# A change to a kernel

A Trainium2 kernel in raw Bass. Each change is traced through the code before it is run; then its result is given, and at the end why.

## The inputs

From the reference program:

~~~python
kernel_name = 'mk_gnn_ffn_d2_gnn_r32_2df3e9'
~~~

The reference program's inputs, by name, type and shape:

~~~text
x: float32 [3125, 256]
src: int32 [53125]
dst: int32 [53125]
edge_weight1: float32 [53125, 1]
L0_gnn_Wq: float32 [256, 256]
L0_gnn_Wk: float32 [256, 256]
L0_gnn_Wv: float32 [256, 256]
L0_gnn_Wp: float32 [256, 256]
L0_gnn_bp: float32 [256]
L0_gnn_ln1_g: float32 [256]
L0_gnn_ln1_b: float32 [256]
L0_gnn_ln2_g: float32 [256]
L0_gnn_ln2_b: float32 [256]
L0_gnn_W1: float32 [256, 1024]
L0_gnn_b1: float32 [1024]
L0_gnn_W2: float32 [1024, 256]
L0_gnn_b2: float32 [256]
L0_ffn_router_w: float32 [8, 256]
L0_ffn_w1: float32 [8, 256, 256]
L0_ffn_b1: float32 [8, 256]
L0_ffn_w2: float32 [8, 256, 256]
L0_ffn_b2: float32 [8, 256]
L1_gnn_W0: float32 [256, 256]
L1_gnn_b0: float32 [256]
L1_gnn_g0: float32 [256]
L1_gnn_beta0: float32 [256]
L1_gnn_W1: float32 [256, 256]
L1_gnn_b1: float32 [256]
L1_gnn_g1: float32 [256]
L1_gnn_beta1: float32 [256]
L1_ffn_Wr: float32 [256, 8]
L1_ffn_br: float32 [8]
L1_ffn_ln_g: float32 [8, 256]
L1_ffn_ln_b: float32 [8, 256]
L1_ffn_W1: float32 [8, 256, 1024]
L1_ffn_b1: float32 [8, 1024]
L1_ffn_W2: float32 [8, 1024, 256]
L1_ffn_b2: float32 [8, 256]
~~~

## The kernel

This version passes the check below. Parts that the changes do not touch are left out, as marked.

~~~python
import math
import numpy as np
import concourse.bass as bass
from concourse import mybir
from contextlib import ExitStack
F32 = mybir.dt.float32
F16 = mybir.dt.float16
I32 = mybir.dt.int32
U16 = mybir.dt.uint16
ALU = mybir.AluOpType
ACT = mybir.ActivationFunctionType
AX = mybir.AxisListType
ALL_MAX = bass.bass_isa.ReduceOp.max
P = 128
N = 3125
D = 256
KD = D // P
NT = -(-N // P)
# ... lines 19 to 21 left out
GT = 2
GTURN = 8
GPACK = 512
HEADS, HD = 8, 32
FFN = 1024
EPS = 1e-5
NEXP, TOPK = 8, 2
BT = 256
# ... lines 30 to 48 left out
C_IDENT = 0
C_IOTA = C_IDENT + P
C_TRI = C_IOTA + P
C_ONES = C_TRI + P
# ... lines 53 to 55 left out
C_RANK = C_TRASH + NT * TOPK
C_TILE1 = C_RANK + NT * NEXP
C_TILER = C_TILE1 + ETP
C_WCOL = C_TILER + ETP
# ... lines 60 to 88 left out
    def __init__(self, eng, sem):
        self.eng, self.sem, self.n = eng, sem, 0
# ... lines 91 to 121 left out
def wait_if(eng, sem, value):
    if not isinstance(value, int) or value > 0:
        eng.wait_ge(sem, value)
# ... lines 125 to 139 left out
def at(i, n=1):
    return bass.ds(i, n)
def column(ap, n):
    return ap[:, at(n)]
def finish_ln(k, tag):
    nc, ST = k["nc"], k["ST"]
    with ExitStack() as s:
        tmp = s.enter_context(nc.sbuf_tensor("ln_tmp" + tag, [P, 5, NT + 1], F32))
        msum, diff, m2, sq, std = (tmp[:, j, :] for j in range(5))
        var = k["VAR"][:]
        step = s.enter_context(nc.semaphore("ln_step" + tag))
        var_ready = s.enter_context(nc.semaphore("ln_var_ready" + tag))
        std_ready = s.enter_context(nc.semaphore("ln_std_ready" + tag))
# ... lines 153 to 166 left out
            link(dve.scalar_tensor_tensor(out=k["NMR"][:], in0=msum, scalar=-0.5, in1=k["RSTD"][:],
                                          op0=ALU.mult, op1=ALU.mult))
# ... lines 169 to 172 left out
def load_and_group(k):
    nc, a, C, ST = k["nc"], k["a"], k["C"], k["ST"]
    TC = ETP // TCH
    ident, ones = C[:, C_IDENT:C_IDENT + P], C[:, C_ONES:C_ONES + P]
    with ExitStack() as s:
        def sb(name, shape, dt=F32):
            return s.enter_context(nc.sbuf_tensor(name, shape, dt))
        def sem(name):
            return s.enter_context(nc.semaphore(name))
# ... lines 182 to 201 left out
        pD = s.enter_context(nc.psum_tensor("p_dst", [TC, TCH, P], F32))
# ... lines 203 to 349 left out
        def sb(name, shape, dt=F32):
            return s.enter_context(nc.sbuf_tensor("adj_" + name, shape, dt))
        def sem(name):
            return s.enter_context(nc.semaphore("adj_" + name))
# ... lines 354 to 491 left out
def normalise(eng, k, out, rows, n):
    return eng.tensor_scalar(out, rows, column(k["RSTD"], n), column(k["NMR"], n), ALU.mult, ALU.add)
# ... lines 494 to 496 left out
    nc, a, C, X, QX = k["nc"], k["a"], k["C"], k["X"], k["QX"]
    finish_ln(k, "0")
    ident = C[:, C_IDENT:C_IDENT + P]
    with ExitStack() as s:
        def sb(name, shape, dt=F32):
            return s.enter_context(nc.sbuf_tensor(name, shape, dt))
        def sem(name):
            return s.enter_context(nc.semaphore(name))
# ... lines 505 to 508 left out
        sq = [sb(f"qk_square{b}", [P, 2 * D]) for b in range(2)]
# ... lines 510 to 512 left out
        pT = [s.enter_context(nc.psum_tensor(f"p_hT{b}", [P, KD, P], F32)) for b in range(2)]
        pQ = [s.enter_context(nc.psum_tensor(f"p_q{b}", [P, 2 * D], F32)) for b in range(2)]
        pKV = [s.enter_context(nc.psum_tensor(f"p_kv{b}", [P, 2 * D], F32)) for b in range(2)]
        w_in, h_ready, turned, hT_ready = sem("w_in"), sem("h_ready"), sem("turned"), sem("hT_ready")
# ... lines 517 to 609 left out
            def turn(n, b):
                pe.wait_ge(h_ready, n + 1)
                wait_if(pe, hT_ready, n - 1)
                for c in range(KD):
                    mm = pe.transpose(pT[b][:, c, :], hs[b][:, c * P:(c + 1) * P], ident)
                mm.then_inc(turned, 1)
# ... lines 616 to 635 left out
def attention_edges(k):
    nc, a, C, QX, ACC = k["nc"], k["a"], k["C"], k["QX"], k["ACC"]
    ident, where = C[:, C_IDENT:C_IDENT + P], k["WHERE"]
    ENG = mybir.EngineType
    RING = GTURN
    with ExitStack() as s:
        def sb(name, shape, dt=F32):
            return s.enter_context(nc.sbuf_tensor(name, shape, dt))
        def sem(name):
            return s.enter_context(nc.semaphore(name))
# ... lines 646 to 656 left out
        pT = [s.enter_context(nc.psum_tensor(f"p_turned{q}", [P, 4, P], F32)) for q in range(2)]
# ... lines 658 to 660 left out
        oh_ready, turned, oht_ready, q_ready = sem("oh_ready"), sem("oh_turned"), sem("oht_ready"), sem("q_ready")
# ... lines 662 to 728 left out
        def _(act):
# ... lines 730 to 744 left out
            def step(u, r, i, first):
# ... lines 746 to 750 left out
                for j in range(GT):
                    ins = act.activation(wv[r % 4][:, j, D:VW], red[q][:, j, :], ACT.Exp, scale=1.0 / math.sqrt(HD),
                                         bias=column(k["BIAS"], t + j))
# ... lines 754 to 764 left out
        def _(pe):
            def turn(u, r, q):
                pe.wait_ge(oh_ready, u + 1)
                wait_if(pe, oht_ready, u - 1)
                for j in range(GT):
                    mm = pe.transpose(pT[q][:, j, :], oh[r][:, j, :], ident)
                mm.then_inc(turned, 1)
# ... lines 772 to 800 left out
def attention_max(k):
    nc, a, C, QX = k["nc"], k["a"], k["C"], k["QX"]
    ident, iota = C[:, C_IDENT:C_IDENT + P], C[:, C_IOTA:C_IOTA + P]
    FAR = 1e30
    with ExitStack() as s:
        def sb(name, shape, dt=F32):
            return s.enter_context(nc.sbuf_tensor("amax_" + name, shape, dt))
        def sem(name):
            return s.enter_context(nc.semaphore("amax_" + name))
# ... lines 810 to 814 left out
        pT = s.enter_context(nc.psum_tensor("amax_p_turned", [P, 4 * P], F32))
# ... lines 816 to 818 left out
        oh_ready, turned, oht_ready, q_ready = sem("oh_ready"), sem("turned"), sem("oht_ready"), sem("q_ready")
# ... lines 820 to 822 left out
        def over_edge_tiles(eng, step_of):
            groups = eng.value_load(k["MAXRUNS"][0:1, 0:1], min_val=1, max_val=NG)
            tiles = eng.value_load(k["MAXRUNS"][0:1, 1:2], min_val=1, max_val=GT)
# ... lines 826 to 889 left out
def attention_out(k):
    nc, a, C, X, ACC, R, ST = k["nc"], k["a"], k["C"], k["X"], k["ACC"], k["R"], k["ST"]
    ident = C[:, C_IDENT:C_IDENT + P]
    with ExitStack() as s:
        def sb(name, shape, dt=F32):
            return s.enter_context(nc.sbuf_tensor(name, shape, dt))
        def sem(name):
            return s.enter_context(nc.semaphore(name))
# ... lines 898 to 901 left out
        part = [sb(f"proj_part{b}", [P, D]) for b in range(2)]
        pT = [s.enter_context(nc.psum_tensor(f"p_attn_turned{b}", [P, 4, P], F32)) for b in range(2)]
        pO = [s.enter_context(nc.psum_tensor(f"p_proj{b}", [P, 4 * P], F32)) for b in range(2)]
        w_in, step_done, o_ready, turned = sem("proj_w_in"), sem("rec_step"), sem("attn_ready"), sem("attn_turned")
# ... lines 906 to 909 left out
        def _(sp):
            sp.dma_start(w[:], a["w_p"]).then_inc(w_in, 16)
            sp.dma_start(bp[:], a["rows0"][:, 0, :]).then_inc(w_in, 16)
        @block.vector
        def _(dve):
# ... lines 915 to 917 left out
            def divide(n, b):
                wait_if(dve, turned, n - 1)
# ... lines 920 to 927 left out
                dve.scalar_tensor_tensor(out=part[b][:].unsqueeze(1), in0=X[:, at(n), :], scalar=column(k["RSTD"], n),
                                         in1=pO[b][:, 0:D].unsqueeze(1), op0=ALU.mult,
                                         op1=ALU.add).then_inc(part_ready, 1)
                dve.wait_ge(part_ready, n + 1)
                dve.scalar_tensor_tensor(out=R[:, at(n), :], in0=part[b][:].unsqueeze(1), scalar=column(k["NMR"], n),
                                         in1=bp[:].unsqueeze(1), op0=ALU.add, op1=ALU.add).then_inc(r_ready, 1)
# ... lines 934 to 937 left out
            dve.wait_ge(w_in, 32)
            over_tiles(dve, step)
        @block.scalar
        def _(act):
            def step(n, b, i, first, last):
                act.wait_ge(turned, n + 1)
                wait_if(act, mm_done, n - 1)
                act.copy(oT[b][:], pT[b][:, 0:KD, :]).then_inc(oT_ready, 1)
            over_tiles(act, step)
        @block.tensor
        def _(pe):
            def turn(n, b):
                pe.wait_ge(o_ready, n + 1)
                wait_if(pe, oT_ready, n - 1)
                for c in range(KD):
                    mm = pe.transpose(pT[b][:, c, :], o[b][:, c * P:(c + 1) * P], ident)
                mm.then_inc(turned, 1)
# ... lines 955 to 963 left out
            pe.wait_ge(w_in, 32)
            over_tiles(pe, step)
def ffn_blocks(k):
    nc, a, C, R, ST = k["nc"], k["a"], k["C"], k["R"], k["ST"]
    ident = C[:, C_IDENT:C_IDENT + P]
# ... lines 969 to 976 left out
    with ExitStack() as s:
        def sb(what, shape, dt=F32):
            return s.enter_context(nc.sbuf_tensor("ffn" + what, shape, dt))
        def sem(what):
            return s.enter_context(nc.semaphore("ffn" + what))
        pack = sb("_weights", [P, SIZE])
        rows = [sb(f"_rows{b}", [P, BR, D]) for b in range(2)]
        tT = [sb(f"_turned{b}", [P, KD, BT]) for b in range(2)]
# ... lines 985 to 987 left out
        pT = s.enter_context(nc.psum_tensor("ffn_p_turned", [P, KD, BT], F32))
        pH = [s.enter_context(nc.psum_tensor(f"ffn_p_hidden{c}", [P, 4 * P], F32)) for c in range(NH)]
        pY = [[s.enter_context(nc.psum_tensor(f"ffn_p_y{b}{r}", [P, 4 * P], F32)) for r in range(BR)]
              for b in range(2)]
        pack_in, gb_in = sem("_pack_in"), sem("_gb_in")
        rows_ready, turned, tT_ready = sem("_rows_ready"), sem("_turned_done"), sem("_tt_ready")
        hidden_done, gelu_done, y_done = sem("_hidden_done"), sem("_gelu_done"), sem("_y_done")
        y_ready, fin, norm, scaled = sem("_y_ready"), sem("_finish"), sem("_norm"), sem("_scaled")
# ... lines 996 to 1001 left out
        def _(dve):
            def prepare(j, b):
# ... lines 1004 to 1009 left out
                dve.tensor_tensor(rows[b][:], rows[b][:], gb[:, 0, :].unsqueeze(1).to_broadcast(wide),
                                  ALU.mult).then_inc(scaled, 1)
                dve.wait_ge(scaled, j + 1)
                dve.tensor_tensor(rows[b][:], rows[b][:], gb[:, 1, :].unsqueeze(1).to_broadcast(wide),
                                  ALU.add).then_inc(rows_ready, 1)
            def copy_turned(j, b):
                dve.wait_ge(turned, j + 1)
                wait_if(dve, hidden_done, HC * (j - 1))
                dve.tensor_copy(tT[b][:], pT[:]).then_inc(tT_ready, 1)
# ... lines 1019 to 1038 left out
        def _(act):
            def step(j, b, i, first, last):
                if not first:
                    act.wait_ge(y_done, j - 1)
                for h in range(HC):
                    act.wait_ge(hidden_done, HC * j + h + 1)
                    act.activation(hid[b][:, h, :], pH[h % NH][:, 0:BT], ACT.Gelu,
                                   bias=pack[:, B1 + h:B1 + h + 1]).then_inc(gelu_done, 1)
# ... lines 1047 to 1049 left out
        def _(pe):
            def turn(j, b):
                pe.wait_ge(rows_ready, j + 1)
                wait_if(pe, tT_ready, j)
                for r in range(BR):
                    for c in range(KD):
                        mm = pe.transpose(pT[:, c, r * P:(r + 1) * P], rows[b][:, r, c * P:(c + 1) * P], ident)
                mm.then_inc(turned, 1)
            def step(j, b, i, first, last):
                pe.wait_ge(tT_ready, j + 1)
                for h in range(HC):
                    c = h % NH
                    wait_if(pe, gelu_done, HC * j + h + 1 - (NH if h >= NH else 0) - (0 if h >= NH else h + 1))
                    for d in range(KD):
                        lo = W1 + d * hidden + h * P
                        mm = pe.matmul(pH[c][:, 0:BT], pack[:, lo:lo + P], tT[b][:, d, :], start=(d == 0),
                                       stop=(d == KD - 1))
                    mm.then_inc(hidden_done, 1)
                if not last:
                    turn(j + 1, 1 - b)
# ... lines 1070 to 1072 left out
                    for r in range(BR):
                        mm = pe.matmul(pY[b][r][:, 0:D], hid[b][:, h, r * P:(r + 1) * P],
                                       pack[:, W2 + h * D:W2 + (h + 1) * D], start=(h == 0), stop=(h == HC - 1))
                mm.then_inc(y_done, 1)
            turn(0, 0)
# ... lines 1078 to 1086 stand in the diff
        self.router = stack.enter_context(nc.sbuf_tensor(tag + "w", [P, KD, NEXP], F32))
        self.tT = [stack.enter_context(nc.sbuf_tensor(f"{tag}turned{b}", [P, KD, P], F32)) for b in range(2)]
        self.pT = [stack.enter_context(nc.psum_tensor(f"{tag}p_turned{b}", [P, 4, P], F32)) for b in range(2)]
        self.pL = stack.enter_context(nc.psum_tensor(tag + "p_raw", [P, 4 * P], F32))
        self.w_in, self.turned, self.tT_ready, self.times_w, self.done = (
            sem("w_in"), sem("turned"), sem("tt_ready"), sem("times_w"), sem("done"))
    def sync(self, sp):
        sp.dma_start(self.router[:], self.k["a"][f"router{self.layer}"]).then_inc(self.w_in, 16)
# ... lines 1095 to 1112 stand in the diff
        for c in range(KD):
            mm = pe.matmul(self.pL[:, NEXP * NT:NEXP * (NT + 1)], ones, self.router[:, c, :], start=(c == 0),
                           stop=(c == KD - 1))
        turn(0)
        for n in range(NT):
            if n + 1 < NT:
                turn(n + 1)
# ... lines 1120 to 1128 stand in the diff
def ffn(k):
    nc, a, X, R, ST = k["nc"], k["a"], k["X"], k["R"], k["ST"]
    finish_ln(k, "1")
    ffn_blocks(k)
    finish_ln(k, "2")
    with ExitStack() as s:
        gb = s.enter_context(nc.sbuf_tensor("ln2_rows", [P, 2, D], F32))
        gb_in, normed = s.enter_context(nc.semaphore("ln2_rows_in")), s.enter_context(nc.semaphore("normed"))
# ... lines 1137 to 1143 stand in the diff
        @block.sync
        def _(sp):
            sp.dma_start(gb[:], a["rows0"][:, 3:5, :]).then_inc(gb_in, 16)
            logits.sync(sp)
        @block.tensor
        def _(pe):
            logits.tensor(pe, x_ready)
        @block.scalar
        def _(act):
            for c, part in chunks_:
                for n in range(part.start, part.stop):
                    ins = act.activation(R[:, n, :], R[:, n, :], ACT.Identity, bias=k["NMR"][:, n:n + 1],
                                         scale=k["RSTD"][:, n:n + 1])
                ins.then_inc(normed, 1)
                if c:
                    logits.scalar(act, chunks_[c - 1][1])
            logits.scalar(act, chunks_[-1][1])
# ... lines 1161 to 1168 left out
        def _(dve):
            link = Chain(dve, step_done)
            dve.wait_ge(gb_in, 16)
            for c, part in chunks_:
                dve.wait_ge(normed, c + 1)
                link(dve.tensor_tensor(R[:, part, :], R[:, part, :], gb[:, 0:1, :].to_broadcast(wide(part)), ALU.mult))
                dve.wait_ge(b_added, c + 1)
                dve.tensor_tensor(X[:, part, :], X[:, part, :], R[:, part, :], ALU.add).then_inc(x_ready, 1)
                dve.wait_ge(x_ready, c + 1)
# ... lines 1178 to 1180 left out
def moe_route(k, layer):
# ... lines 1182 to 1185 left out
    with ExitStack() as s:
        def sb(name, shape, dt=F32):
            return s.enter_context(nc.sbuf_tensor(tag + name, shape, dt))
        def sem(name):
            return s.enter_context(nc.semaphore(tag + name))
        rbias = sb("b", [P, NT * NEXP])
        lg, prob, cand, hit1, hit2 = (sb(n, byexp) for n in ("logits", "prob", "cand", "hit1", "hit2"))
        top = sb("top", [P, NT])
        m1, m2, rank, wsum = (sb(n, [P, NT]) for n in ("first", "second", "rank", "wsum"))
        member, cum, slot = sb("member", bytok), k["RUN"], sb("slot", byexp)
        before = sb("before", bytok)
# ... lines 1197 to 1202 left out
        w_in, step_done = sem("w_in"), sem("step")
# ... lines 1204 to 1207 left out
        def _(sp):
            if layer == 1:
                sp.dma_start(rbias[:], a["rbias1"]).then_inc(w_in, 16)
        @block.vector
        def _(dve):
# ... lines 1213 to 1221 left out
            if layer == 1:
                dve.wait_ge(w_in, 16)
# ... lines 1224 to 1228 left out
            dve.tensor_tensor(lg[:], lg[:], wide(top[:]), ALU.subtract).then_inc(diff_ready, 1)
# ... lines 1230 to 1282 left out
        def _(pe):
# ... lines 1284 to 1286 left out
            pe.matmul(pTot[:, 0:NEXP * NT], ones, members, start=True, stop=True).then_inc(sums_ready, 1)
def second_ln(k):
    nc = k["nc"]
    with ExitStack() as s:
        std = s.enter_context(nc.sbuf_tensor("std2", [P, NT + 1], F32))
        std_ready, step = s.enter_context(nc.semaphore("std2_ready")), s.enter_context(nc.semaphore("ln2_step"))
        block = s.enter_context(nc.Block())
        @block.scalar
        def _(act):
            act.activation(std[:], k["RSTD2"][:], ACT.Sqrt, bias=k["EPSC"][:, 0:1]).then_inc(std_ready, 1)
        @block.vector
        def _(dve):
            link = Chain(dve, step)
            dve.wait_ge(std_ready, 1)
# ... lines 1301 to 1303 left out
class Order:
    def __init__(self, k, stack, tag, p_keys, p_rows):
        nc = k["nc"]
        self.k, self.p_keys, self.p_rows = k, p_keys, p_rows
        def sb(name, shape, dt=F32):
            return stack.enter_context(nc.sbuf_tensor(tag + name, shape, dt))
        self.limit, self.cut = sb("limit", [P, 1]), sb("cut", [P, 2, NEXP])
        self.edge, self.seen, self.count = sb("edge", [P, 2]), sb("seen", [P, 2, NEXP * NT]), sb("count", [P, 2])
        self.under, self.expert, self.past = sb("under", [P, NEXP - 1]), sb("expert", [P, 1]), sb("past", [P, 1])
        self.tiles, self.group_i, self.group = sb("tiles", [P, 2]), sb("group_i", [P, 1], I32), sb("group", [P, 1])
        self.key, self.diag, self.less = sb("key", [P, 1]), sb("key_diag", [P, P]), sb("less", [P, NB])
        self.pos, self.hit, self.word = sb("pos", [P, 1]), sb("pos_onehot", [P, NB]), sb("word", [P, 1])
        self.first, self.by = sb("first_tile", [1, NB]), sb("needed_by", [1, NGRP, NB])
        self.need, self.need_i = sb("need", [1, NGRP]), sb("need_i", [1, NGRP], I32)
        self.step, self.diag_ready, self.keys_ready, self.hit_ready, self.rows_done, self.ready = (
            stack.enter_context(nc.semaphore(tag + what)) for what in
            ("step", "diag_ready", "keys_ready", "hit_ready", "rows_done", "ready"))
    def vector(self, dve):
        k, C = self.k, self.k["C"]
        link = Chain(dve, self.step)
        pid, ident = C[:, C_WCOL:C_WCOL + 1], C[:, C_IDENT:C_IDENT + P]
# ... lines 1325 to 1328 left out
        link(dve.scalar_tensor_tensor(out=self.cut[:, 1, :], in0=self.cut[:, 0, :], scalar=-float(BT), in1=ends,
                                      op0=ALU.add, op1=ALU.min))
# ... lines 1331 to 1338 left out
        link(dve.scalar_tensor_tensor(out=self.tiles[:], in0=self.expert[:, 0:1].to_broadcast([P, 2]), scalar=-float(NT),
                                      in1=self.count[:], op0=ALU.mult, op1=ALU.add))
        link(dve.tensor_scalar(self.tiles[:], self.tiles[:], 0.0, float(NT - 1), ALU.max, ALU.min))
        link(dve.tensor_scalar(self.key[:], self.tiles[:, 0:1], float(P), pid, ALU.mult, ALU.add))
        link(dve.scalar_tensor_tensor(out=self.key[:], in0=self.past[:], scalar=float(64 * P), in1=self.key[:],
                                      op0=ALU.mult, op1=ALU.add))
        dve.tensor_scalar(self.diag[:], ident, self.key[:, 0:1], None, ALU.mult).then_inc(self.diag_ready, 1)
        link(dve.scalar_tensor_tensor(out=self.tiles[:, 1:2], in0=self.past[:], scalar=float(P), in1=self.tiles[:, 1:2],
                                      op0=ALU.mult, op1=ALU.add))
# ... lines 1348 to 1351 left out
        link(dve.scalar_tensor_tensor(out=self.word[:], in0=self.expert[:], scalar=64.0, in1=pid, op0=ALU.mult,
                                      op1=ALU.add))
# ... lines 1354 to 1383 left out
def experts(k, layer):
    nc, a, C, X, ST = k["nc"], k["a"], k["C"], k["X"], k["ST"]
    ident = C[:, C_IDENT:C_IDENT + P]
    hidden, affine, name, tag = (D, FFN)[layer], layer == 1, f"experts{layer}", f"experts{layer}_"
# ... lines 1388 to 1393 left out
    RING = 8
    with ExitStack() as s:
        def sb(what, shape, dt=F32):
            return s.enter_context(nc.sbuf_tensor(tag + what, shape, dt))
        def sem(what):
            return s.enter_context(nc.semaphore(tag + what))
        pack = k["PACK"] = [sb(f"pack{b}", [P, SIZE]) for b in range(2)]
        pack_in = k["PACK_IN"] = [sem(f"pack_in{b}") for b in range(2)]
        normed = sb("normed", [P, NT, D]) if layer else k["R"][:, 0:NT, :]
# ... lines 1403 to 1405 left out
        tT = [sb(f"turned{b}", [P, KD, BT]) for b in range(2)]
# ... lines 1407 to 1411 left out
        pT = s.enter_context(nc.psum_tensor(tag + "p_turned", [P, KD, BT], F32))
        pH = [s.enter_context(nc.psum_tensor(f"{tag}p_hidden{c}", [P, 4 * P], F32)) for c in range(NH)]
        pY = [[s.enter_context(nc.psum_tensor(f"{tag}p_y{b}{r}", [P, 4 * P], F32)) for r in range(BR)]
              for b in range(2)]
        rows_in = [sem(f"rows_in{b}") for b in range(2)]
        turned, tT_ready = sem("turned_done"), sem("tt_ready")
# ... lines 1418 to 1420 left out
        slots_ready, first_done, x_ready, stored = sem("slots_ready"), sem("first_done"), sem("x_ready"), sem("stored")
# ... lines 1422 to 1424 left out
        order = Order(k, s, tag, pY[1][0], pY[1][1])
        normed_ready, landed = sem("normed_ready"), sem("landed")
        rstd, nmr = (k["RSTD2"], k["NMR2"]) if layer else (k["RSTD"], k["NMR"])
# ... lines 1428 to 1435 left out
        def _(sp):
# ... lines 1437 to 1480 left out
            if layer:
                whole = N // P
                for lo in range(0, whole, 6):
                    hi = min(lo + 6, whole)
                    sp.wait_ge(x_ready, hi)
                    sp.dma_start(a["out"][lo * P:hi * P, :].rearrange("(t p) d -> p t d", p=P),
                                 X[:, lo:hi, :]).then_inc(stored, 16)
                sp.wait_ge(x_ready, NT)
# ... lines 1489 to 1491 left out
        def _(pool):
            for n in range(NT):
                pool.wait_ge(normed_ready, n + 1)
                for j in range(TOPK):
                    pool.indirect_dma_start(a["slots_in"], bass.IndirectOffsetOnAxis(ap=k["SLOT"][:, n, j:j + 1], axis=0),
                                            normed[:, n, :], None).then_inc(scattered[n // GN], 16)
# ... lines 1498 to 1503 left out
            pool.wait_ge(order.ready, 1)
            if not layer:
                pool.tensor_tensor(normed[:], normed[:], X[:, 0:NT, :], ALU.add).then_inc(residual, 1)
# ... lines 1507 to 1518 left out
        def _(dve):
            def copy_turned(j, b):
                dve.wait_ge(turned, j + 1)
# ... lines 1522 to 1529 left out
                ins.then_inc(tT_ready, 1)
# ... lines 1531 to 1546 left out
            def add_second(n):
                dve.wait_ge(first_done, n + 1)
                dve.scalar_tensor_tensor(out=X[:, n, :], in0=back[:, n, 1, :], scalar=k["W12"][:, n, 1:2],
                                         in1=sums[n % RING][:], op0=ALU.mult, op1=ALU.add).then_inc(x_ready, 1)
            def spread_of(n):
                dve.wait_ge(x_ready, n + 1)
# ... lines 1553 to 1573 left out
        def _(act):
            def copy_weights(j, b):
                _, e = block_of(nc, mybir.EngineType.Activation, k, j)
                act.copy(pack[b][:, 0:G], every[:, at(e), :].squeeze(1)).then_inc(copied, 1)
            def step(j, b, i, first, last):
# ... lines 1579 to 1584 left out
                for h in range(HC):
                    act.wait_ge(hidden_done, HC * j + h + 1)
                    act.activation(hid[b][:, h, :], pH[h % NH][:, 0:BT], ACT.Gelu,
                                   bias=pack[b][:, B1 + h:B1 + h + 1]).then_inc(gelu_done, 1)
            act.activation(warm[:], k["EPSC"][:], ACT.Gelu)
            if not layer:
                act.wait_ge(order.ready, 1)
                act.wait_ge(every_in, 16 * NEXP)
# ... lines 1593 to 1595 left out
        def _(pe):
            def turn(j, b):
                pe.wait_ge(rows_in[b], 16 * (half[0] + 1))
                wait_if(pe, tT_ready, j)
                for r in range(BR):
                    for c in range(KD):
                        mm = pe.transpose(pT[:, c, r * P:(r + 1) * P], rows[b][:, r, c * P:(c + 1) * P], ident)
                mm.then_inc(turned, 1)
            def step(j, b, i, first, last):
# ... lines 1605 to 1609 left out
                pe.wait_ge(tT_ready, j + 1)
                for h in range(HC):
                    c = h % NH
                    wait_if(pe, gelu_done, HC * j + h + 1 - (NH if h >= NH else 0) - (0 if h >= NH else h + 1))
                    for d in range(KD):
                        lo = W1 + d * hidden + h * P
# ... lines 1616 to 1631 left out
def moe(k, layer):
    nc = k["nc"]
    with ExitStack() as s:
        for name, shape, dt in (("W12", [P, NT, TOPK], F32), ("SLOT", [P, NT, TOPK], I32),
                                ("CSLOT", [P, NT, TOPK], I32), ("EPAIRS", [1, 1], I32), ("RUN", [P, NEXP, NT], F32),
                                ("ENDS", [P, NEXP + 1], F32), ("ADJ", [P, NEXP], F32), ("BINC", [P, NEXP], F32),
# ... lines 1638 to 1644 left out
        if layer == 0:
            finish_ln(k, "4")
def gnn_layer(k, layer):
    nc, a, C, X, R, ST = k["nc"], k["a"], k["C"], k["X"], k["R"], k["ST"]
    ident, ones = C[:, C_IDENT:C_IDENT + P], C[:, C_ONES:C_ONES + P]
# ... lines 1650 to 1655 stand in the diff
            def sb(name, shape, dt=F32):
                return s.enter_context(nc.sbuf_tensor(tag + name, shape, dt))
            def sem(name):
                return s.enter_context(nc.semaphore(tag + name))
            w, y = sb("w", [P, KD, D]), sb("y", [P, NT, D])
            z = [sb(f"z{b}", [P, D]) for b in range(2)]
            zT = [sb(f"z_turned{b}", [P, KD, P]) for b in range(2)]
            raw = [sb(f"counts{r}", [P, 2, QS], U16) for r in range(RING)]
            wide = [sb(f"counts_wide{b}", [P, HS]) for b in range(2)]
            total = [sb(f"column_sums{h}", [P, HS]) for h in range(2)] if layer == 0 else None
            pB = [s.enter_context(nc.psum_tensor(f"{tag}p{b}", [P, 4 * P], F32)) for b in range(8)]
            w_in, raw_in = sem("w_in"), [sem(f"counts_in{r}") for r in range(RING)]
            wide_ready, wide_used, summed = sem("counts_ready"), sem("counts_used"), sem("summed")
            z_ready, turned, zT_ready = sem("z_ready"), sem("turned"), sem("zt_ready")
# ... lines 1670 to 1676 stand in the diff
                bank = 6 if j < 2 else (j - 2) // 2
                return pB[bank], j % 2 * D, bank
            pT, pY, pD = pB[6], pB[7], pB[7]
            def by_four(eng, h, step_of):
                with eng.Fori(0, NT // 4) as i:
                    for c in range(4):
                        step_of(NT * h + 4 * i + c, 4 * i + c, (NT * h + c) % RING, (NT * h + c) % 2, False)
                step_of(NT * h + NT - 1, NT - 1, (NT * h + NT - 1) % RING, (NT * h + NT - 1) % 2, True)
            @block.sync
            def _(sp):
                sp.dma_start(w[:], a[f"w_g{layer}"]).then_inc(w_in, 16)
                sp.dma_start(brows[:], a[f"rows_g{layer}"]).then_inc(w_in, 16)
# ... lines 1689 to 1699 left out
            def _(act):
                act.sem_inc(wide_ready, RING)
# ... lines 1702 to 1704 left out
                def widen(g, r, b, turn):
                    act.wait_ge(raw_in[r], turn)
                    act.wait_ge(wide_used, g + 1)
                    if layer == 0:
                        act.wait_ge(summed, g + 1)
                    act.copy(wide[b][:], raw[r][:].rearrange("p q s -> p (q s)")).then_inc(wide_ready, 1)
                def copy_turned(n, b):
                    act.wait_ge(turned, n + 1)
                    wait_if(act, y_done, n - 1)
                    act.copy(zT[b][:], pT[:, 0:D].rearrange("p (c t) -> p c t", c=KD)).then_inc(zT_ready, 1)
                copy_turned(0, 0)
                copy_turned(1, 1)
                widen(0, 0, 0, 64)
                widen(1, 1, 1, 64)
                copy_turned(2, 0)
                with act.Fori(0, (NT - 5) // 4) as i:
                    for c in range(4):
                        g = 4 * i + c + 2
                        widen(g, (c + 2) % RING, c % 2, 64 * (i + (c + 2) // RING + 1))
                        copy_turned(g + 1, (c + 1) % 2)
                for g in range(NT - 3, NT):
# ... lines 1726 to 1736 stand in the diff
                def make_z(n, b):
                    wait_if(dve, turned, n - 1)
                    if layer == 0:
                        normalise(dve, k, z[b][:].unsqueeze(1), X[:, at(n), :], n).then_inc(z_ready, 1)
                    else:
                        dve.tensor_copy(z[b][:].unsqueeze(1), R[:, at(n), :]).then_inc(z_ready, 1)
                def take_y(n):
                    dve.wait_ge(y_done, n + 1)
                    dve.tensor_copy(y[:, at(n), :], pY[:, 0:D].unsqueeze(1)).then_inc(y_ready, 1)
                def add_up(g, h, b):
                    if layer == 0:
                        dve.wait_ge(wide_ready, g + 1 + RING)
                        dve.wait_ge(summed, g + 2)
                        dve.tensor_tensor(total[h][:], total[h][:], wide[b][:], ALU.add).then_inc(summed, 1)
                def take_half(h):
                    lo, count = HALVES[h]
                    if layer == 0:
                        deg = k["INVDEG"][:, lo:lo + count]
                        dve.wait_ge(deg_done, h + 1)
                        link(dve.tensor_scalar(deg, pD[:, 0:count], 1.0, None, ALU.max))
                        link(dve.reciprocal(deg, deg))
                    dve.wait_ge(wide_used, NT * (h + 1) + 2)
                    def spread_of(j):
                        dve.wait_ge(r_ready, h * HALVES[0][1] + j + 1)
                        dve.bn_stats(ST[:, lo + j, :], R[:, lo + j, :])
                    dve.wait_ge(biased, NT)
                    for j in range(count):
                        bank, off, _ = slot_of(h, j)
                        dve.scalar_tensor_tensor(out=R[:, lo + j, :], in0=bank[:, off:off + D],
                                                 scalar=k["INVDEG"][:, lo + j:lo + j + 1], in1=R[:, lo + j, :],
                                                 op0=ALU.mult, op1=ALU.add).then_inc(r_ready, 1)
                        if j:
# ... lines 1769 to 1775 left out
                with dve.Fori(0, (NT - 3) // 2) as i:
                    for c in range(2):
                        n = 2 * i + c
                        take_y(n + 1)
                        make_z(n + 3, (c + 1) % 2)
                        add_up(n, 0, c)
                for n in range(NT - 3, NT):
                    if n + 1 < NT:
# ... lines 1784 to 1794 stand in the diff
                if layer == 0:
                    for h in range(2):
                        pool.memset(total[h][:], 0.0).then_inc(cleared, 1)
                pool.wait_ge(w_in, 32)
                with pool.Fori(0, NT) as n:
                    pool.wait_ge(y_ready, n + 1)
                    pool.wait_ge(z_ready, n + 1)
                    pool.tensor_tensor(R[:, at(n), :], y[:, at(n), :], brows[:, 0:1, :], ALU.add).then_inc(biased, 1)
            @block.tensor
            def _(pe):
                def turn(n, b):
                    pe.wait_ge(z_ready, n + 1)
                    wait_if(pe, zT_ready, n)
                    for c in range(KD):
                        mm = pe.transpose(pT[:, c * P:(c + 1) * P], z[b][:, c * P:(c + 1) * P], ident)
                    mm.then_inc(turned, 1)
                def times_w(n, b):
                    pe.wait_ge(zT_ready, n + 1)
                    wait_if(pe, y_ready, n)
                    for c in range(KD):
                        mm = pe.matmul(pY[:, 0:D], zT[b][:, c, :], w[:, c, :], start=(c == 0), stop=(c == KD - 1))
                    mm.then_inc(y_done, 1)
                def sum_up(g, n, h, b, first, last):
                    pe.wait_ge(wide_ready, g + 1 + RING)
                    if h == 0:
                        pe.wait_ge(y_ready, n + 1)
                    for j in range(HALVES[h][1]):
                        bank, off, index = slot_of(h, j)
                        if first and h and off == 0 and index < 6:
                            pe.wait_ge(r_ready, 2 * index + 2)
# ... lines 1825 to 1834 left out
                def step_of(n, h, b, first, last):
                    if h == 0:
                        if not isinstance(n, int) or n + 1 < NT:
                            times_w(n + 1, (1 - b))
                        if not isinstance(n, int) or n + 2 < NT:
                            turn(n + 2, b)
                    sum_up(NT * h + n, n, h, (b + NT * h) % 2, first, last)
                turn(0, 0)
                turn(1, 1)
                pe.wait_ge(w_in, 32)
                times_w(0, 0)
                for h in range(2):
                    step_of(0, h, 0, True, False)
                    with pe.Fori(0, (NT - 3) // 2) as i:
# ... lines 1849 to 1851 left out
                    step_of(NT - 1, h, 0, False, True)
                    degrees(h)
        finish_ln(k, f"_gnn{layer}")
        with ExitStack() as s:
            def sem(name):
# ... lines 1857 to 1864 stand in the diff
                def _(sp):
                    logits.sync(sp)
# ... lines 1867 to 1873 stand in the diff
                    dve.wait_ge(silu_done, c + 1)
                    dve.tensor_tensor(X[:, part, :], X[:, part, :], R[:, part, :], ALU.add).then_inc(x_ready, 1)
                    dve.wait_ge(x_ready, c + 1)
                    for n in range(part.start, part.stop):
# ... lines 1878 to 1887 stand in the diff
                if layer == 1:
                    add_chunk(*chunks_[-1])
            @block.scalar
            def _(act):
                def normed_chunk(part):
                    for n in range(part.start, part.stop):
# ... lines 1894 to 1909 stand in the diff
SCRATCH = [("groups", (NG,), I32), ("adj", (NW, NQ, WD, QS), U16), ("kv", (NT * P, KVW), F32), ("slots_in", (NSLOT + 2 * BT, D), F32), ("slots_out", (NSLOT + 2 * BT, D), F32)]
def chunks(w):
    r, c = w.shape
    return np.ascontiguousarray(w.reshape(r // P, P, c).transpose(1, 0, 2))
def spread(row):
# ... lines 1915 to 1917 left out
def expert_packs(w1, b1, g, b, w2, b2):
    out = []
    for e in range(len(w1)):
        out.append(np.concatenate([chunks(w1[e]).reshape(P, -1), chunks(w2[e]).reshape(P, -1), cols(b1[e]),
                                   cols(g[e]), cols(b[e]), spread(b2[e])], axis=1))
    return np.stack(out)
def layout(inputs):
# ... lines 1925 to 1930 left out
    return {
# ... lines 1932 to 1940 left out
        "rbias1": spread(np.tile(i["L1_ffn_br"], NT)),
# ... lines 1942 to 2005 left out
~~~

## The check

Each version is built for the chip and then run in the instruction-level simulator with its race detector on. The run must end, and the outputs must be finite and agree with the reference within bounds. A version can fail by a data race, a semaphore race, a deadlock, NaN or inf, wrong values, a read of memory that it has not written, or a refusal by the build. The simulator fills memory that was never written with NaN and refuses most reads of bytes that still belong to an earlier tile.

## Change 1, to the kernel above

~~~diff
--- before.py
+++ after.py
@@ -1078,9 +1078,9 @@
             pe.wait_ge(pack_in, 16)
             over_tiles(pe, step, BLOCKS)
 class Logits:
-    def __init__(self, k, stack, layer, chunks_):
+    def __init__(self, k, stack, layer, chunks_, tiles):
         nc = k["nc"]
-        self.k, self.layer, self.chunks = k, layer, chunks_
+        self.k, self.layer, self.chunks, self.tiles = k, layer, chunks_, tiles
         tag = f"logits{layer}_"
         def sem(name):
             return stack.enter_context(nc.semaphore(tag + name))
@@ -1095,18 +1095,20 @@
     def tensor(self, pe, x_ready):
         X, C = self.k["X"], self.k["C"]
         ident, ones = C[:, C_IDENT:C_IDENT + P], C[:, C_ONES:C_ONES + P]
-        def turn(n):
+        def turn(p):
+            n = self.tiles[p]
             for c, part in self.chunks:
                 if n == part.start:
                     pe.wait_ge(x_ready, c + 1)
-            wait_if(pe, self.tT_ready, n - 1)
+            wait_if(pe, self.tT_ready, p - 1)
             for c in range(KD):
-                mm = pe.transpose(self.pT[n % 2][:, c, :], X[:, n, c * P:(c + 1) * P], ident)
+                mm = pe.transpose(self.pT[p % 2][:, c, :], X[:, n, c * P:(c + 1) * P], ident)
             mm.then_inc(self.turned, 1)
-        def times_w(n):
-            pe.wait_ge(self.tT_ready, n + 1)
+        def times_w(p):
+            n = self.tiles[p]
+            pe.wait_ge(self.tT_ready, p + 1)
             for c in range(KD):
-                mm = pe.matmul(self.pL[:, NEXP * n:NEXP * (n + 1)], self.tT[n % 2][:, c, :], self.router[:, c, :],
+                mm = pe.matmul(self.pL[:, NEXP * n:NEXP * (n + 1)], self.tT[p % 2][:, c, :], self.router[:, c, :],
                                start=(c == 0), stop=(c == KD - 1))
             mm.then_inc(self.times_w, 1)
         pe.wait_ge(self.w_in, 16)
@@ -1120,9 +1122,10 @@
             times_w(n)
     def scalar(self, act, part):
         for n in range(part.start, part.stop):
-            act.wait_ge(self.turned, n + 1)
-            wait_if(act, self.times_w, n - 1)
-            act.copy(self.tT[n % 2][:], self.pT[n % 2][:, 0:KD, :]).then_inc(self.tT_ready, 1)
+            p = self.tiles.index(n)
+            act.wait_ge(self.turned, p + 1)
+            wait_if(act, self.times_w, p - 1)
+            act.copy(self.tT[p % 2][:], self.pT[p % 2][:, 0:KD, :]).then_inc(self.tT_ready, 1)
     def finish(self, act):
         act.wait_ge(self.times_w, NT)
         act.copy(self.k["RAW"][:].rearrange("p t e -> p (t e)"), self.pL[:, 0:NEXP * (NT + 1)])
@@ -1137,7 +1140,7 @@
         step_done, x_ready = s.enter_context(nc.semaphore("ffn_step")), s.enter_context(nc.semaphore("ffn_x_ready"))
         b_added = s.enter_context(nc.semaphore("ln2_b_added"))
         chunks_ = [(c, slice(lo, hi)) for c, (lo, hi) in enumerate(((0, 6), (6, 12), (12, 17), (17, 22), (22, NT)))]
-        logits = Logits(k, s, 0, chunks_)
+        logits = Logits(k, s, 0, chunks_, list(range(NT)))
         block = s.enter_context(nc.Block())
         def wide(part):
             return [P, part.stop - part.start, D]
@@ -1650,6 +1653,9 @@
     tag = f"gnn{layer}_"
     HALVES = ((HS // P, NT - HS // P), (0, HS // P))
     RING = 4
+    FIRST, EARLY = HALVES[0]
+    AHEAD, TURNS = 4, (NT - 5) // 4
+    PAIRS = EARLY // 2
     with ExitStack() as outer:
         brows = outer.enter_context(nc.sbuf_tensor(tag + "brows", [P, 3, D], F32))
         with ExitStack() as s:
@@ -1670,7 +1676,13 @@
             y_done, y_ready = sem("y_done"), sem("y_ready")
             deg_done, r_ready, step = sem("deg_done"), sem("r_ready"), sem("step")
             cleared, biased = sem("sums_cleared"), sem("bias_added")
+            small = sb("ln_small", [P, 5, EARLY])
+            var_ready, std_ready = sem("early_var"), sem("early_std")
+            normed, scaled, shifted = sem("early_normed"), sem("early_scaled"), sem("early_shifted")
+            silu_done, x_ready = sem("early_silu"), sem("early_x")
             block = s.enter_context(nc.Block())
+            def pair(p, n=2):
+                return at(FIRST + 2 * p, n)
             def slot_of(h, j):
                 if h == 0:
                     return pB[j // 2], j % 2 * D, j // 2
@@ -1726,11 +1738,23 @@
                     widen(g, g % RING, g % 2, 64 * (g // RING + 1))
                     if g + 1 < NT:
                         copy_turned(g + 1, (g + 1) % 2)
-                with act.Fori(0, NT // 4) as i:
+                def silu(p):
+                    act.wait_ge(shifted, p + 1)
+                    act.activation(R[:, pair(p), :], R[:, pair(p), :], ACT.Silu).then_inc(silu_done, 1)
+                for g in range(NT, NT + AHEAD):
+                    widen(g, g % RING, g % 2, 64 * (g // RING + 1))
+                act.wait_ge(var_ready, 1)
+                act.activation(small[:, 4, :], k["VAR"][:, FIRST:FIRST + EARLY], ACT.Sqrt,
+                               bias=k["EPSC"][:, 0:1]).then_inc(std_ready, 1)
+                with act.Fori(0, TURNS) as i:
                     for c in range(4):
-                        g = NT + 4 * i + c
-                        widen(g, (NT + c) % RING, (NT + c) % 2, 64 * (i + (NT + c) // RING + 1))
+                        g = NT + AHEAD + c
+                        widen(g + 4 * i, g % RING, g % 2, 64 * (i + g // RING + 1))
+                        if c == 2:
+                            silu(i)
                 widen(2 * NT - 1, (2 * NT - 1) % RING, (2 * NT - 1) % 2, 64 * ((2 * NT - 1) // RING + 1))
+                for p in range(TURNS, PAIRS):
+                    silu(p)
             @block.vector
             def _(dve):
                 link = Chain(dve, step)
@@ -1784,11 +1808,58 @@
                         take_y(n + 1)
                     add_up(n, 0, n % 2)
                 take_half(0)
-                if layer == 0:
-                    with dve.Fori(0, NT // 2) as i:
-                        for c in range(2):
-                            add_up(NT + 2 * i + c, 1, (NT + c) % 2)
-                    add_up(2 * NT - 1, 1, 1)
+                def early_variance():
+                    st = ST[:, FIRST:FIRST + EARLY, :]
+                    msum, diff, m2, sq = (small[:, j, :] for j in range(4))
+                    link(dve.tensor_tensor(msum, st[:, :, 1], st[:, :, 4], ALU.add))
+                    link(dve.tensor_tensor(diff, st[:, :, 1], st[:, :, 4], ALU.subtract))
+                    link(dve.tensor_tensor(m2, st[:, :, 2], st[:, :, 5], ALU.add))
+                    link(dve.tensor_tensor(sq, diff, diff, ALU.mult))
+                    link(dve.tensor_scalar(m2, m2, 1.0 / D, None, ALU.mult))
+                    dve.scalar_tensor_tensor(out=k["VAR"][:, FIRST:FIRST + EARLY], in0=sq, scalar=0.25, in1=m2,
+                                             op0=ALU.mult, op1=ALU.add).then_inc(var_ready, 1)
+                def early_factors():
+                    rstd = k["RSTD"][:, FIRST:FIRST + EARLY]
+                    dve.wait_ge(std_ready, 1)
+                    link(dve.reciprocal(rstd, small[:, 4, :]))
+                    link(dve.scalar_tensor_tensor(out=k["NMR"][:, FIRST:FIRST + EARLY], in0=small[:, 0, :],
+                                                  scalar=-0.5, in1=rstd, op0=ALU.mult, op1=ALU.mult))
+                def affine(p):
+                    for r in range(2):
+                        tile = R[:, at(FIRST + 2 * p + r), :]
+                        normalise(dve, k, tile, tile, FIRST + 2 * p + r).then_inc(normed, 1)
+                    dve.wait_ge(normed, 2 * p + 2)
+                    wide_rows = [P, 2, D]
+                    dve.tensor_tensor(R[:, pair(p), :], R[:, pair(p), :], brows[:, 1:2, :].to_broadcast(wide_rows),
+                                      ALU.mult).then_inc(scaled, 1)
+                    dve.wait_ge(scaled, p + 1)
+                    dve.tensor_tensor(R[:, pair(p), :], R[:, pair(p), :], brows[:, 2:3, :].to_broadcast(wide_rows),
+                                      ALU.add).then_inc(shifted, 1)
+                def add_to_x(p):
+                    dve.wait_ge(silu_done, p + 1)
+                    dve.tensor_tensor(X[:, pair(p), :], X[:, pair(p), :], R[:, pair(p), :], ALU.add).then_inc(x_ready, 1)
+                    dve.wait_ge(x_ready, p + 1)
+                    for r in range(2):
+                        dve.bn_stats(ST[:, at(FIRST + 2 * p + r), :], X[:, at(FIRST + 2 * p + r), :])
+                early_variance()
+                dve.wait_ge(w_in, 32)
+                for g in range(NT, NT + AHEAD):
+                    add_up(g, 1, g % 2)
+                early_factors()
+                with dve.Fori(0, TURNS) as i:
+                    for c in range(4):
+                        if c == 3 and layer == 1:
+                            add_to_x(i)
+                        g = NT + AHEAD + c
+                        add_up(g + 4 * i, 1, g % 2)
+                        if c == 0:
+                            affine(i)
+                for p in range(TURNS, PAIRS):
+                    affine(p)
+                add_up(2 * NT - 1, 1, 1)
+                if layer == 1:
+                    for p in range(TURNS, PAIRS):
+                        add_to_x(p)
                 take_half(1)
             @block.gpsimd
             def _(pool):
@@ -1857,8 +1928,10 @@
                 return s.enter_context(nc.semaphore(tag + name))
             normed, scaled, shifted, silu_done = sem("normed"), sem("scaled"), sem("shifted"), sem("silu_done")
             x_ready = sem("x_ready")
-            chunks_ = [(c, slice(5 * c, 5 * c + 5)) for c in range(NT // 5)]
-            logits = Logits(k, s, 1, chunks_) if layer == 1 else None
+            late = HALVES[1][1]
+            chunks_ = [(c, slice(lo, hi)) for c, (lo, hi) in enumerate(((0, 5), (5, 9), (9, late)))]
+            order = list(range(late, NT)) + list(range(late))
+            logits = Logits(k, s, 1, chunks_, order) if layer == 1 else None
             block = s.enter_context(nc.Block())
             if layer == 1:
                 @block.sync
@@ -1867,7 +1940,6 @@
                 @block.tensor
                 def _(pe):
                     logits.tensor(pe, x_ready)
-            CH = 5
             @block.vector
             def _(dve):
                 def add_chunk(c, part):
@@ -1878,10 +1950,11 @@
                         dve.bn_stats(ST[:, n, :], X[:, n, :])
                 for c, part in chunks_:
                     dve.wait_ge(normed, c + 1)
-                    dve.tensor_tensor(R[:, part, :], R[:, part, :], brows[:, 1:2, :].to_broadcast([P, CH, D]),
+                    wide_rows = [P, part.stop - part.start, D]
+                    dve.tensor_tensor(R[:, part, :], R[:, part, :], brows[:, 1:2, :].to_broadcast(wide_rows),
                                       ALU.mult).then_inc(scaled, 1)
                     dve.wait_ge(scaled, c + 1)
-                    dve.tensor_tensor(R[:, part, :], R[:, part, :], brows[:, 2:3, :].to_broadcast([P, CH, D]),
+                    dve.tensor_tensor(R[:, part, :], R[:, part, :], brows[:, 2:3, :].to_broadcast(wide_rows),
                                       ALU.add).then_inc(shifted, 1)
                     if layer == 1 and c:
                         add_chunk(*chunks_[c - 1])
@@ -1894,16 +1967,25 @@
                         ins = act.activation(R[:, n, :], R[:, n, :], ACT.Identity, bias=k["NMR"][:, n:n + 1],
                                              scale=k["RSTD"][:, n:n + 1])
                     ins.then_inc(normed, 1)
-                normed_chunk(chunks_[0][1])
-                for c, part in chunks_:
-                    if c + 1 < len(chunks_):
-                        normed_chunk(chunks_[c + 1][1])
+                def turned_early(lo, hi):
+                    if layer == 1:
+                        logits.scalar(act, slice(late + lo, late + hi))
+                def silu_chunk(c, part):
                     act.wait_ge(shifted, c + 1)
                     act.activation(R[:, part, :], R[:, part, :], ACT.Silu).then_inc(silu_done, 1)
-                    if layer == 1 and c:
-                        logits.scalar(act, chunks_[c - 1][1])
+                normed_chunk(chunks_[0][1])
+                turned_early(0, 2)
+                normed_chunk(chunks_[1][1])
+                turned_early(2, 4)
+                silu_chunk(*chunks_[0])
+                normed_chunk(chunks_[2][1])
+                turned_early(4, 8)
+                silu_chunk(*chunks_[1])
+                turned_early(8, EARLY)
+                silu_chunk(*chunks_[2])
                 if layer == 1:
-                    logits.scalar(act, chunks_[-1][1])
+                    for _, part in chunks_:
+                        logits.scalar(act, part)
                     logits.finish(act)
         if layer == 1:
             finish_ln(k, "5")
~~~

### Trace

**Step 1. The diff, hunk by hunk.**
- `Logits` takes `tiles`. `turn`, `times_w` and `scalar` count a position `p` for semaphores and parity (`pT[p % 2]`, `tT[p % 2]`), and a tile `n` for `X` and `pL` columns.
- `ffn` passes `list(range(NT))`.
- `gnn_layer` gets `FIRST, EARLY, AHEAD, TURNS, PAIRS`, the buffer `small` and eight `early_*` semaphores.
- ScalarE, second half: four `widen`, a Sqrt, a loop with `silu(i)`, the last `widen`, the tail `silu`.
- VectorE, after `take_half(0)`: `early_variance`, four `add_up`, `early_factors`, a loop with `affine` and `add_to_x`, then tails.
- Second block: chunks (0,5), (5,9), (9,late), order late tiles first, and new ScalarE sequencing.

**Step 2. Constants.** NT = ceil(3125/128) = 25. `slot_of` offers 12 slots in banks 0..5 for h=0 and 14 for h=1. HS itself is left out. The split that fits a count of 25 and the old waits is 13 and 12, so FIRST=13, EARLY=12, PAIRS=6, TURNS=20//4=5. Pairs cover 13..24. `small` costs 5*12*4 = 240 bytes per partition. In the second block late=13, and 13..24 plus 0..12 is all 25 tiles.

**Step 3. `widen` counts.** First come g=25..28. In the loop at i=0, g=29,30,31,32; at i=2, 37..40; at i=4, 45..48; then 49. The raw turn is `64 * (i + g // RING + 1)`. For i=2, base 30: 64*(2+7+1)=640, and real g=38 gives 64*(9+1)=640. Slot and parity are unchanged because 4i is a multiple of 4. The counts agree.

**Step 4. Can the two engines block each other?** ScalarE issues widen 25..28, then waits `var_ready`. VectorE increments that before its `add_up`, so the wait is met. In layer 0 `widen(g)` waits `summed >= g + 1`, which means add_up(g-2), because `add_up(g)` itself waits g+2. widen(28) needs add_up(26), which VectorE runs before `early_factors`. VectorE then waits `std_ready`, which follows widen(28).
Trip i=0: widen 29,30,31, `silu(0)`, widen 32. VectorE: add_up 29, affine(0), add_up 30,31, `add_to_x(0)` in layer 1, add_up 32. `silu(0)` needs `shifted >= 1`, from affine(0), which needs only widen 29. In layer 1 `add_to_x(0)` needs silu(0). No cycle exists. Trip i=4 has the same form with 45..48. At the tail affine(5) comes before add_up(49), widen(49) needs add_up(47), and silu(5) needs affine(5). All are met.

**Step 5. Factors and overwrites.** Layer 0's `make_z` reads RSTD and NMR of tiles 13..24. Does the reciprocal overwrite them too early? VectorE's `take_y(24)` waits `y_done`, which follows PE's wait for `z_ready`, so the reads are over. `small[:, 4]` is written by ScalarE before `std_ready`. `small[:, 0]` was linked. RSTD and NMR are linked before `affine`. `brows` is guarded by `dve.wait_ge(w_in, 32)`. Pool's writes of R are closed by `dve.wait_ge(biased, NT)`.

**Step 6. `affine` and `add_to_x`.** Two normalises bring `normed` to 2p+2, which is waited. `scaled` p+1 is waited, `shifted` releases Silu, and `silu_done` releases the residual. `x_ready` is waited before `bn_stats`. Each read after write has its semaphore. Layer 0 leaves X alone, and the `finish_ln` after the block recomputes the factors.

**Step 7. What does `early_variance` read, and who wrote it?** Its first instruction is `link(dve.tensor_tensor(msum, st[:, :, 1], st[:, :, 4], ALU.add))`, with `st = ST[:, 13:25, :]`. The writer is `spread_of`:
`dve.wait_ge(r_ready, ...)` then `dve.bn_stats(ST[:, lo + j, :], R[:, lo + j, :])`.
That printed statement has no `then_inc`. The wait before it covers R, not ST. For count=12 the last `bn_stats` writes ST[:, 24, :] on the same engine, after the last `r_ready` increment, so no semaphore value shows that it has completed.
Between the two, `early_variance` has only Python slices and no wait. Formerly ST was read in `finish_ln`, after the block ended, so the missing increment was harmless. Now the reader follows in the same stream.

**Step 8. Does queue order close this?** The Trainium skill's VectorE page says the pipeline DRAIN does not make a same-engine read after write safe, and that stale values were measured between two consecutive ops without a semaphore. The code follows this elsewhere: `part_ready`, `scaled`, `x_ready` and every `link` have a wait before the dependent read. `Chain`'s body is left out. In this block a wait inside it could count only instructions passed to it, and neither this `bn_stats` nor anything printed between it and the read is passed. The lines ending `take_half` are also left out; a wait there could not name the printed increment-free instruction, though another later instruction might be present. Nothing printed orders the pair.

**Step 9. Logits in the new order.** Positions 0..11 are tiles 13..24, whose X was finished in the previous block; none equals a chunk start 0, 5 or 9. Position 12 is tile 0 and waits `x_ready >= 1`. PE runs turn(12) before times_w(11), so it stops with `times_w` at 11. ScalarE at p=11 needs turned 12 and `times_w >= 10`; both are met, so it reaches `silu_chunk(2)`. VectorE's add of chunk 0 needs only silu 0. Tiles 5 and 9 wait for 2 and 3. For p=2 `tT[0]` is reused after times_w 1. `pL` groups still finish one at a time on PE.

**Step 10. Second block chunks.** normed 1, normed 2, silu 1, normed 3, silu 2, silu 3 on ScalarE match VectorE's order. Broadcast widths 5, 4 and 4 follow `part`. ScalarE's in-place Silu follows `shifted`.

**Step 11. Weighing.** Counts, wakeups and the logits permutation hold. The one open place is the read of ST[:, 24, :] in `early_variance` directly behind an unsignalled `bn_stats` on VectorE. It is met in the first GNN layer on every schedule, as a same-engine read after write that no semaphore orders. The forecast is a data race report on ST; the residual doubt rests on the unseen end of `take_half`.

Verdict before the run: it fails with a data race (chance of passing: 27 in 100).

### Result

The version failed with a data race.

~~~text
RaceCondition: Single-core race (core 0)
READ(ST_kept) without proper synchronization with prior op WRITE(ST_kept) which is DVE instruction #2428, but this READ is only synchronized with DVE instructions through #2427.
Prior Instruction I-8174 : DVE BNStats wait:S[gnn0_r_ready]>=11 out=[dt.float32@ST_kept_set+138:[[156, 128], [1, 6]]] in=[dt.float32@R_kept_set+5888:[[6656, 128], [1, 256]]] 
Current Instruction I-8177 : DVE TensorTensor out=[dt.float32@gnn0_ln_small_set:[[60, 128], [1, 12]]] in=[dt.float32@ST_kept_set+79:[[156, 128], [6, 12]], dt.float32@ST_kept_set+82:[[156, 128], [6, 12]]] op=AluOpType.add  update:S[gnn0_step]++1
~~~

## Trying a fix

Step 7 found it. ST_kept+138 is 23*6, and r_ready>=11 is j=10: tile 23, where the step named tile 24. Both statistics end unsignalled. The gnn0_ln_small read is covered only through #2427. The repair must signal each bn_stats and wait for 12.

~~~diff
--- before.py
+++ after.py
@@ -1681,4 +1681,5 @@
             normed, scaled, shifted = sem("early_normed"), sem("early_scaled"), sem("early_shifted")
             silu_done, x_ready = sem("early_silu"), sem("early_x")
+            stats_ready = sem("early_stats")
             block = s.enter_context(nc.Block())
             def pair(p, n=2):
@@ -1783,5 +1784,5 @@
                     def spread_of(j):
                         dve.wait_ge(r_ready, h * HALVES[0][1] + j + 1)
-                        dve.bn_stats(ST[:, lo + j, :], R[:, lo + j, :])
+                        dve.bn_stats(ST[:, lo + j, :], R[:, lo + j, :]).then_inc(stats_ready, 1)
                     dve.wait_ge(biased, NT)
                     for j in range(count):
@@ -1810,4 +1811,5 @@
                 take_half(0)
                 def early_variance():
+                    dve.wait_ge(stats_ready, EARLY)
                     st = ST[:, FIRST:FIRST + EARLY, :]
                     msum, diff, m2, sq = (small[:, j, :] for j in range(4))
~~~

The wait for EARLY, 12, counts every first-half bn_stats, so all reads of ST in `early_variance` follow tiles 13 to 24. The 13 increments of take_half(1) come later on the same engine, after that wait. The patch adds one semaphore. The left-out end of take_half likely calls spread_of once per tile; fewer calls would deadlock. A fault in the loops or in the new logits order may still be hidden, but steps 3 to 10 found none. Chance of passing: 84 in 100.

The patched version passed the check.

The pass confirms that an increment on each `bn_stats` and a wait for 12 close the race, and that the guess at the left-out end of `take_half`, one `spread_of` per tile, held; the patched version was not run on a chip. This cures the fault: the first sum needs all twelve tiles, so no overlap or part of the change is given up. "The gnn0_ln_small read" is misnamed: `out=[dt.float32@gnn0_ln_small_set` is that instruction's output, and it reads ST. "The repair must signal each bn_stats" is too strict: an increment on the last `bn_stats` alone, with a wait for it, would cover the earlier ones of the same engine. Passing each `bn_stats` to `link` would likely order them too, though the body of `Chain` is left out.

## Why change 1 failed

A wait orders the compute instructions whose increments it counts and the compute instructions that come before them on the same engine. The last `r_ready` wait therefore reaches #2427 and covers the statistics before it, but not the `bn_stats` of tiles 23 and 24 that follow. A wait on a writer's input does not cover the writer's output, even on one engine. The check applies this rule, and the Trainium skill's VectorE page agrees that the DRAIN does not make a same-engine read after write safe.

On the chip, tile 24's write is likely adjacent to the read, the kind of pair that page measured stale, so harm is likely. Before the change, `finish_ln` read ST only after the block had ended.

The trace in hindsight. The forecast was right, and step 7 decided it.

Step 11 is false in "The one open place is the read of ST[:, 24, :]": tile 23 is open too. Step 1 miscounts in "eight `early_*` semaphores": the diff adds seven (`early_var`, `early_std`, `early_normed`, `early_scaled`, `early_shifted`, `early_silu`, `early_x`), which changes nothing in the verdict.

Step 2 inferred 13 and 12 with HS left out, and the message's offset and count confirm it. Step 8's doubt, a possible wait in the left-out end of `take_half` or in `Chain`, is settled by the report.

The patched version keeps the other new code of steps 3 to 6, 9 and 10, and its pass supports what those steps concluded.

To carry over. When a reader moves from after a block into the same VectorE stream as its writer, check that the writer, or a later compute instruction of its engine, increments a semaphore and that the reader waits for that increment, or that an explicit drain stands between the two.
